# A change to a kernel

A Trainium2 kernel in raw Bass. Each change is traced through the code before it is run; then its result is given, and at the end why.

## The inputs

From the reference program:

~~~python
kernel_name = 'mk_adaln_attn_ffn_d1_seqx_r4_448bc6'
~~~

The reference program's inputs, by name, type and shape:

~~~text
x: float32 [32, 64, 1024]
itok_B_3_7: int32 [32]
itok_B_6_15: int32 [32]
L0_cond_weight: float32 [8, 1024, 1024]
L0_attn_w_qkv: float32 [3072, 1024]
L0_attn_q_ln_w: float32 [1024]
L0_attn_q_ln_b: float32 [1024]
L0_attn_k_ln_w: float32 [1024]
L0_attn_k_ln_b: float32 [1024]
L0_attn_w_out: float32 [1024, 1024]
L0_cond2_base_weight: float32 [1024, 1024]
L0_cond2_base_bias: float32 [1024]
L0_cond2_lora_A_w: float32 [32, 16, 1024]
L0_cond2_lora_B_w: float32 [32, 1024, 16]
L0_ffn_W: float32 [1024, 1024]
L0_ffn_b: float32 [1024]
L0_ffn_A: float32 [64, 1024]
L0_ffn_B: float32 [1024, 64]
L0_ffn_gate_w: float32 [4, 1024]
L0_ffn_gate_b: float32 [4]
~~~

## The kernel

This version passes the check below. Parts that the changes do not touch are left out, as marked.

~~~python
from contextlib import ExitStack
from functools import partial
import numpy as np
import concourse.bass as bass
from concourse import mybir
ALU = mybir.AluOpType
ACT = mybir.ActivationFunctionType
AX_X = mybir.AxisListType.X
F32 = mybir.dt.float32
F32R = mybir.dt.float32r
I32 = mybir.dt.int32
P = 128
MASKED = -3.0e38
# ... lines 14 to 20 stand in the diff
    B, S, D = x.shape
    E = w_cond.shape[0]
    KC = D // P
    NT = B * S // P
    PAIRS = NT // 2
    HEADS = 32
# ... lines 27 to 32 stand in the diff
    NG = gate_w.shape[0]
    AG = MAXR + NG
    R2 = 2 * RANK
    FCH = (D + AG) // 3
    FW = D + AG
    LT = B * RANK // P
    GT = KC + LT
# ... lines 40 to 52 stand in the diff
    ffn_b_rows = ffn_b.rearrange("(o p) r -> p o r", p=P)
    def dram(name, chunked):
        return nc.dram_tensor(name, (NT, P, KC, P) if chunked else (NT, P, D), F32).ap()
    xT_d = dram("xT_d", True)
    cT_d = dram("cT_d", True)
# ... lines 58 to 62 left out
    with ExitStack() as ctx:
        def sb(name, shape, dt=F32, scope=ctx):
            return scope.enter_context(nc.sbuf_tensor(name, shape, dt))
        def sem(name):
            return ctx.enter_context(nc.semaphore(name))
        def sem2(name):
            return [sem(f"{name}{u}") for u in range(2)]
        ident = sb("ident", [P, P])
        ids_sb = sb("ids_sb", [1, 2 * B], I32)
# ... lines 72 to 76 left out
        wait_pad = sb("wait_pad", [P, 1])
# ... lines 78 to 92 stand in the diff
        w0_lo = sb("w0_lo", [P, KC, D], F32R, early)
        alibi = sb("alibi", [P, HEADS, S], F32, early)
# ... lines 95 to 110 left out
        act_raw = sb("act_raw", [P, 2, KC, P])
        act_hi = sb("act_hi", [P, 2, KC, P], F32R)
        act_lo = sb("act_lo", [P, 2, KC, P], F32R)
# ... lines 114 to 144 left out
        acc = [bank("acc0"), bank("acc1")]
        wps = [bank("wps0"), bank("wps1")]
        xps = [bank(f"xps{n}") for n in range(4)]
# ... lines 148 to 162 stand in the diff
        acc_free = [sem(f"acc_free{c}") for c in range(3)]
        stats_step, var_ready, std_ready = (sem(n) for n in ("stats_step", "var_ready", "std_ready"))
        nat_ready, turned, tr_ready, tr_stored = (sem2(n) for n in ("nat_ready", "turned", "tr_ready", "tr_stored"))
        q_loaded, k_loaded, scores_done, scores_biased, max_ready, shifted, exp_ready, sum_ready, rsum_ready, probs_ready, pT_done = (
            sem(n) for n in ("q_loaded", "k_loaded", "scores_done", "scores_biased", "max_ready", "shifted",
# ... lines 168 to 179 left out
        ag_done, ag_ready, gate_step, gate_exp, a_ready, aT_done, aT_ready = (
            sem(n) for n in ("ag_done", "ag_ready", "gate_step", "gate_exp", "a_ready", "aT_done", "aT_ready"))
        from_one_pe = [*turned, *c_turned, *pT_used]
        from_one_act = [*cT_ready, *tr_ready, *pT_ready]
        from_one_dve = [*acc_free, scores_biased]
        from_one_sp = [*cT_stored, *tr_stored, *out_stored]
# ... lines 186 to 215 stand in the diff
                    main(p, 2 * j + 1, j, 1)
                    prep(p, j + 1)
                    tail(p, 2 * j, j, 0)
                    mid(p, 2 * j + 1, j, 1)
                    main(p, 2 * j + 2, j + 1, 0)
                    tail(p, 2 * j + 1, j, 1)
                    mid(p, 2 * j + 2, j + 1, 0)
# ... lines 223 to 241 left out
        def over_last(eng, main, tail):
            def pair(j):
                main(2 * j + 1, j, 1)
                tail(2 * j, j, 0)
                main(2 * j + 2, j + 1, 0)
                tail(2 * j + 1, j, 1)
# ... lines 248 to 258 left out
        def acts_in(p, i, u):
            last = GT if p == F else 2 * i + u if p == G else -1
# ... lines 261 to 269 stand in the diff
            if p < O:
                return KC * (p - 1) + b + 1
            return KC * (p - 1) + 4 * (b + 1) if p == O else KC * (p + 2) + b + 1
        block = ctx.enter_context(nc.Block())
        @block.sync
        def _(sp):
            start(sp, from_one_sp)
            sp.dma_start(ids_sb[0:1, 0:B], ids_expert.rearrange("(a n) -> a n", a=1)).then_inc(ids_in, 16)
            sp.dma_start(ids_sb[0:1, B:2 * B], ids_lora.rearrange("(a n) -> a n", a=1)).then_inc(ids_in, 16)
# ... lines 279 to 330 stand in the diff
                if isinstance(b, int) and b == KC:
                    sp.dma_start(w_raw[0:MAXR, :], ffn_a).then_inc(w_loaded, 16)
                    sp.dma_start(w_raw[MAXR:AG, :], gate_w).then_inc(w_loaded, 16)
                elif p == O:
                    for g in range(4):
                        src = w_out.rearrange("n (c g d) -> n g c d", g=4, d=DH)[bass.ds(b * P, P), g, :, :]
                        sp.dma_start(w_raw[:, g * KC * DH:(g + 1) * KC * DH].rearrange("p (c d) -> p c d", d=DH), src).then_inc(w_loaded, 16)
                else:
                    sp.dma_start(w_raw[:, :], w_rows[p][bass.ds(b * P, P), :]).then_inc(w_loaded, 16)
            def load_act(p, t, i, u):
                sp.wait_ge(act_lo_ready[u], uses(p, i))
# ... lines 342 to 350 stand in the diff
                if p == F:
# ... lines 352 to 406 left out
            def main(p, t, i, u):
                if not (isinstance(t, int) and t >= NT - 2):
                    load_act(p, t + 2, i + 1, u)
                else:
                    load_act(p + 1, u, 0, u)
                if p == V:
                    if isinstance(t, int) and t == 0:
                        for w in range(2):
                            sp.wait_ge(tr_stored[w], 16 * uses(K, 0) + 1)
                    load_qk(t, i, u)
                if p == O:
                    if isinstance(t, int) and t == 0:
                        sp.wait_ge(scores_done, 4 * NT)
                    sp.wait_ge(acc_free[1], NT * O + t)
                    sp.dma_start(aux[:, u, :], x_rows[bass.ds(t, 1), :, :].rearrange("a p d -> p (a d)")).then_inc(res_loaded[u], 16)
# ... lines 422 to 462 left out
            def tail(p, t, i, u):
                sp.wait_ge(tr_ready[u], uses(p, i) + 2)
                sp.dma_start(tr_d[p][bass.ds(t, 1), :, :, :].rearrange("a p k n -> p (a k n)"),
                               tr_sb[:, 1 if p == V else u, :, :].rearrange("p k n -> p (k n)")).then_inc(tr_stored[u], 16)
# ... lines 467 to 556 stand in the diff
                for s in range(2):
# ... lines 558 to 566 left out
            def lora_u(t, u):
# ... lines 568 to 570 left out
                for k in range(KC):
                    last = nc.tensor.matmul(xps[1][0:R2, 0:P], la_T[:, k, :], act_raw[:, u, k, :],
# ... lines 573 to 578 stand in the diff
                for w in range(2):
# ... lines 580 to 588 left out
            def score(t, i, u, step):
# ... lines 590 to 602 left out
                for c in chunks:
                    for g in (2 * half, 2 * half + 1):
                        rows = slice(DH * g, DH * g + DH)
# ... lines 606 to 632 left out
            def main(p, t, i, u):
                pe.wait_ge(act_hi_ready[u], uses(p, i) + 1)
# ... lines 635 to 640 stand in the diff
                    if p == O and isinstance(t, int) and t == 0:
                        between = partial((score, turn_early)[c], NT - 1, PAIRS - 1, 1)
                    products(p, u, c, acc[c][:, :], slice(c * 512, (c + 1) * 512), True, between).then_inc(acc_done[c][u], 1)
            def main_combine(t, i, u):
# ... lines 645 to 649 left out
                for c in range(3):
                    pe.wait_ge(acc_free[c], (NT * G if c < 2 else 0) + t + 1)
                    first, end = (max(c * FCH, min((c + 1) * FCH, AG + m * P)) for m in (n, n + 1))
# ... lines 653 to 664 left out
            def main_last(t, i, u):
# ... lines 666 to 687 left out
                for c in range(3):
                    first = AG if c == 0 else 0
# ... lines 690 to 693 left out
                if not (isinstance(t, int) and t == NT - 1):
# ... lines 695 to 700 stand in the diff
                    pe.wait_ge(v_spread, t + 1)
# ... lines 702 to 722 left out
                pe.wait_ge(tr_ready[u], uses(p, i) + 1)
# ... lines 724 to 731 stand in the diff
            before_last()
            over_last(pe, main_last, nothing)
        @block.scalar
# ... lines 735 to 800 stand in the diff
                for h in range(2):
# ... lines 802 to 808 stand in the diff
                act.wait_ge(acc_done[c][u], uses(p, i) - (uses(G, 0) if c == 2 else 0))
                nc.scalar.activation(act_hi[:, u, :, :], act_raw[:, u, :, :], ACT.Copy).then_inc(act_hi_ready[u], 1)
# ... lines 811 to 829 left out
            def main(p, t, i, u):
# ... lines 831 to 896 left out
            def mid(p, t, i, u):
# ... lines 898 to 906 left out
                for s in range(2):
                    pairs = v_bd[:, s, :, :].rearrange("p (g m) d -> p g m d", g=4)
                    for two in range(2):
                        last = nc.scalar.activation(pairs[two * S:(two + 1) * S, :, :, two * DH:(two + 1) * DH],
# ... lines 911 to 922 stand in the diff
            over_last(act, main_last, nothing)
        @block.vector
        def _(dve):
# ... lines 926 to 967 stand in the diff
                for h in range(2):
# ... lines 969 to 975 stand in the diff
# ... lines 976 to 1106 left out
            def gates(t):
# ... lines 1108 to 1128 left out
                dve.wait_ge(a_ready, 2 * t + 1)
# ... lines 1130 to 1137 stand in the diff
            before_last()
            over_last(dve, main_last, nothing)
        @block.gpsimd
        def _(pool):
# ... lines 1142 to 1148 left out
            nc.gpsimd.affine_select(out=seq_mask[:, :].rearrange("r (s n) -> r s n", s=2), in_=seq_mask[:, :].rearrange("r (s n) -> r s n", s=2),
                                    compare_op=ALU.is_ge, fill=0.0, base=0, pattern=[[-RANK, 2], [0, S]], channel_multiplier=1).then_inc(mask_ready, 1)
# ... lines 1151 to 1162 stand in the diff
            def build_alibi(part):
# ... lines 1164 to 1174 left out
                else:
                    s = part - 3
                    pool.wait_ge(alibi_step, HEADS + 3 + s)
                    rows = alibi[s * S:(s + 1) * S, :, :]
# ... lines 1179 to 1186 left out
            def main(p, t, i, u):
# ... lines 1188 to 1201 left out
            def main_combine(t, i, u):
                if t + 1 < GT:
                    split_act(G, i + u, 1 - u)
                else:
                    split_act(F, 0, 0)
# ... lines 1207 to 1215 stand in the diff
# ... lines 1216 to 1234 left out
~~~

## The check

Each version is built for the chip and then run in the instruction-level simulator with its race detector on. The run must end, and the outputs must be finite and agree with the reference within bounds. A version can fail by a data race, a semaphore race, a deadlock, NaN or inf, wrong values, a read of memory that it has not written, or a refusal by the build. The simulator fills memory that was never written with NaN and refuses most reads of bytes that still belong to an earlier tile.

## Change 1, to the kernel above

~~~diff
--- before.py
+++ after.py
@@ -14,7 +14,7 @@
 CLIP = 8.0
 LN_EPS = 1e-5
 QUARTERS = 4
-RAW_SLOTS = 8
+RAW_SLOTS = 6
 Q, K, V, O, G, F = range(6)
 def adaln_attention_ffn(nc, x, ids_expert, ids_lora, w_cond, w_qkv, q_w, q_b, k_w, k_b, w_out,
                         w_base, b_base, lora_a, lora_b, w_ffn, b_ffn, ffn_a, ffn_b, gate_w, gate_b, out):
@@ -27,6 +27,9 @@
     DH = D // HEADS
     QO = D // QUARTERS
     OB = QO // P
+    HC = KC // 2
+    PASSES = 2 * QUARTERS
+    STEPS = PASSES * NT
     RANK = lora_a.shape[1]
     N_LORA = lora_a.shape[0]
     MAXR = ffn_a.shape[0]
@@ -40,13 +43,15 @@
     ADAPTER_TILES = {2 + 2 * a: a for a in range(LT)}
     COLUMN_TILES = {t: n for n, t in enumerate(t for t in range(GT) if t not in ADAPTER_TILES)}
     assert S * 2 == P and FCH * 3 == D + AG and 4 * R2 == P and 2 * MAXR == P and NG == 4
-    assert RAW_SLOTS == KC and E * OB == 2 * RAW_SLOTS and OB == 2 and E == 8
+    assert OB == 2 and E * OB == NT and KC == 2 * HC
     assert D % 512 == 0 and NT % 2 == 0 and HEADS * S == 2048
     SCALE = float(DH) ** -0.5
     SLOPES = [float(np.float32(1.0) / np.float32(2.0) ** np.float32((h + 1) * 8.0 / HEADS)) for h in range(HEADS)]
     x_rows = x.rearrange("b s d -> (b s) d").rearrange("(t p) d -> t p d", p=P)
     out_rows = out.rearrange("b s d -> (b s) d").rearrange("(t p) d -> t p d", p=P)
-    wc_rows = w_cond.rearrange("e (q ob p) i -> q ob e p i", q=QUARTERS, p=P)
+    wc_rows = w_cond.rearrange("e (q ob p) (h i) -> q h e ob p i", q=QUARTERS, p=P, h=2)
+    wq_rows = w_qkv[0:D, :].rearrange("(o p) (h i) -> o h p i", p=P, h=2)
+    x_halves = x.rearrange("b s d -> (b s) d").rearrange("(t p) (h i) -> t h p i", p=P, h=2)
     w_rows = {Q: w_qkv[0:D, :], K: w_qkv[D:2 * D, :], V: w_qkv[2 * D:3 * D, :], O: w_out, G: w_ffn}
     base_cols = w_base.rearrange("(k p) (i n) -> i p k n", p=P, n=P)
     lora_b_rows = lora_b.rearrange("n (o p) r -> n p o r", p=P)
@@ -78,15 +83,17 @@
         seq_mask = sb("seq_mask", [R2, P])
         w_raw = sb("w_raw", [P, D])
         cond = ExitStack()
-        wc = sb("wc", [P, E, KC, 2, QO], F32R, cond)
-        c_sum = sb("c_sum", [P, 2, 2, QO], F32, cond)
-        x_in = sb("x_in", [P, 2, KC, P], F32, cond)
-        over_w = sb("over_w", [P, 2 * KC * (D + FW) + HEADS * S - 2 * E * KC * QO - 4 * QO - 2 * D], F32, cond)
-        x_tr = sb("x_tr", [P, 2, KC, P], F32, cond)
-        x_st = sb("x_st", [P, 2, KC, 2, 2, S], F32R, cond)
-        wc_raw = sb("wc_raw", [P, RAW_SLOTS, D], F32, cond)
-        c_low = sb("c_low", [S, 2, 2, QO], F32, cond)
+        wc = [sb(f"wc{h}", [P, E, HC, 2, QO], F32R, cond) for h in range(2)]
+        x_st = sb("x_st", [P, 3, HC, 2, 2, S], F32R, cond)
+        over_w = sb("over_w", [P, 2 * KC * (D + FW) + HEADS * S - 4 * E * HC * QO - 3 * HC * 2 * P], F32, cond)
+        x_in = sb("x_in", [P, 3, HC, P], F32, cond)
+        over_act = sb("over_act", [P, 5 * D - 3 * HC * P], F32, cond)
+        x_tr = sb("x_tr", [P, 3, HC, P], F32, cond)
+        c_part = sb("c_part", [P, NT, QO], F32, cond)
+        wc_raw = sb("wc_raw", [P, RAW_SLOTS, HC, P], F32, cond)
+        c_sum = sb("c_sum", [P, 2, QO], F32, cond)
         cT_sb = sb("cT_sb", [P, 2, OB, P], F32, cond)
+        c_low = sb("c_low", [S, 2 * QO], F32, cond)
         cond.close()
         early = ExitStack()
         w0_hi = sb("w0_hi", [P, KC, D], F32R, early)
@@ -148,15 +155,15 @@
         acc3 = [acc[0], acc[1], wps[0]]
         ids_in, ident_ready, cols_in, cols_scaled, consts_ready = (
             sem(n) for n in ("ids_in", "ident_ready", "cols_in", "cols_scaled", "consts_ready"))
-        x_loaded, xT_stored = sem2("x_loaded"), sem2("xT_stored")
-        x_turned, x_copied_a, x_copied_v = (sem(n) for n in ("x_turned", "x_copied_a", "x_copied_v"))
-        wc_loaded = [sem(f"wc_loaded{s}") for s in range(RAW_SLOTS)]
-        wc_turned, wc_hi_ready, wc_lo_ready = (
-            [sem(f"{n}{b}") for b in range(4)] for n in ("wc_turned", "wc_hi_ready", "wc_lo_ready"))
-        xT_loaded, xs_hi_ready, xs_lo_ready, c_low_ready, c_summed, c_ready, cpair_done, c_turned, cT_ready, cT_stored = (
-            sem2(n) for n in ("xT_loaded", "xs_hi_ready", "xs_lo_ready", "c_low_ready", "c_summed", "c_ready",
-                              "cpair_done", "c_turned", "cT_ready", "cT_stored"))
-        cfirst_done, w_loaded = sem("cfirst_done"), sem("w_loaded")
+        x_loaded, xT_stored, xT_loaded = ([sem(f"{n}{r}") for r in range(3)] for n in ("x_loaded", "xT_stored", "xT_loaded"))
+        x_turned = sem("x_turned")
+        x_copied = sem2("x_copied")
+        wc_loaded = [sem(f"wc_loaded{r}") for r in range(RAW_SLOTS)]
+        wc_turned, wc_hi_ready, wc_lo_ready = (sem(n) for n in ("wc_turned", "wc_hi_ready", "wc_lo_ready"))
+        xs_hi_ready, xs_lo_ready, cpair_done, c_low_ready, c_summed = (
+            sem(n) for n in ("xs_hi_ready", "xs_lo_ready", "cpair_done", "c_low_ready", "c_summed"))
+        c_ready, c_turned, cT_ready, cT_stored = (sem2(n) for n in ("c_ready", "c_turned", "cT_ready", "cT_stored"))
+        w_loaded = sem("w_loaded")
         w_turned, w_hi_ready, w_lo_ready = (sem2(n) for n in ("w_turned", "w_hi_ready", "w_lo_ready"))
         act_loaded, act_hi_ready, act_lo_ready = (sem2(n) for n in ("act_loaded", "act_hi_ready", "act_lo_ready"))
         acc_done = [sem2(f"acc_done{c}_") for c in range(3)]
@@ -186,30 +193,32 @@
         def start(eng, counters):
             for counter in counters:
                 eng.sem_inc(counter, 1)
-        def over_tiles(eng, main, tail):
-            def pair(j):
-                main(2 * j + 1, j, 1)
-                tail(2 * j, j, 0)
-                main(2 * j + 2, j + 1, 0)
-                tail(2 * j + 1, j, 1)
-            main(0, 0, 0)
-            with eng.Fori(0, PAIRS - 2) as j:
-                pair(j)
-            pair(PAIRS - 2)
-            main(NT - 1, PAIRS - 1, 1)
-            tail(NT - 2, PAIRS - 1, 0)
-        def over_quarters(blocks, tiles, last_tail):
-            for q in range(QUARTERS):
-                blocks(q, 0)
-                if q > 0:
-                    last_tail(q - 1)
-                blocks(q, 1)
-                tiles(q)
-            last_tail(QUARTERS - 1)
-        def banks(s):
-            return 2 * (s % 2), 2 * (s % 2) + 1
-        def turns(q, m, s):
-            return RAW_SLOTS * q + RAW_SLOTS // 2 * m + s // 2
+        def over_steps(main, tail):
+            for i in range(STEPS):
+                main(i)
+                if i >= 2 and place(i - 2)[1]:
+                    tail(i - 2)
+        def place(i):
+            n, t = divmod(i, NT)
+            return n // 2, n % 2, t, t % 2
+        def c_tiles(i):
+            q, _, t, _ = place(i)
+            return PAIRS * q + t // 2
+        def wc_blocks(i):
+            n, t = divmod(i, NT)
+            if t >= NT - 2:
+                return ()
+            first = NT * (n + 1) + (2 * t if t < 2 else t + 2)
+            return (first, first + 1) if t < 2 else (first,)
+        def wc_bank(g):
+            return (xps[0], xps[1], wps[1])[g % 3]
+        def wc_place(g):
+            n, b = divmod(g, NT)
+            if n == PASSES:
+                o, h = divmod(b, 2)
+                return tuple(w[:, HC * h:HC * (h + 1), o * P:(o + 1) * P] for w in (w0_hi, w0_lo))
+            e, ob = divmod(b, OB)
+            return tuple(wc[n % 2][:, e, :, a, ob * P:(ob + 1) * P] for a in range(2))
         def over_phases(eng, before, main, prep, tail, mid):
             for p in (Q, K, V, O):
                 def pair(j):
@@ -261,9 +270,7 @@
             adapters = sum(t % 2 == u and t <= last for t in ADAPTER_TILES)
             return 16 * (uses(p, i) + 1 + (P // RANK - 1) * adapters)
         def blocks(p, b):
-            return KC * p + b
-        def w_banks(p, b):
-            return xps[2:4] if p == Q and b % 2 else wps
+            return KC * (p - 1) + b
         def nothing(*_):
             pass
         def loads(p, b):
@@ -279,52 +286,50 @@
             with nc.allow_non_contiguous_dma(reason="layer norm weights by column"):
                 for n, col in enumerate((q_w, q_b, k_w, k_b)):
                     sp.dma_start(ln_cols[:, n, :], col.rearrange("(k p) -> p k", p=P)).then_inc(cols_in, 16)
-            def load_block(q, m, s):
-                if q == QUARTERS:
-                    sp.dma_start(wc_raw[:, s, :], w_rows[Q][s * P:(s + 1) * P, :]).then_inc(wc_loaded[s], 16)
-                else:
-                    sp.dma_start(wc_raw[:, s, :], wc_rows[q, s % OB, (RAW_SLOTS * m + s) // OB, :, :]).then_inc(wc_loaded[s], 16)
-            def load_next(q, slots):
-                for s in slots:
-                    sp.wait_ge(wc_turned[banks(s)[1]], turns(q, 1, s) + 1)
-                    load_block(q + 1, 0, s)
-            def load_x(t, u):
-                sp.dma_start(x_in[:, u, :, :].rearrange("p k n -> p (k n)"),
-                             x_rows[bass.ds(t, 1), :, :].rearrange("a p d -> p (a d)")).then_inc(x_loaded[u], 16)
-            def load_xT(q, t, i, u):
-                sp.wait_ge(xs_lo_ready[u], PAIRS * q + i)
-                sp.wait_ge(xT_stored[u], 16 * PAIRS)
-                sp.dma_start(x_tr[:, u, :, :].rearrange("p k n -> p (k n)"),
-                             xT_d[bass.ds(t, 1), :, :, :].rearrange("a p k n -> p (a k n)")).then_inc(xT_loaded[u], 16)
-            def tiles(q):
-                def main(t, j, u):
-                    last = isinstance(t, int) and t >= NT - 2
-                    if q == 0:
-                        if not last:
-                            sp.wait_ge(x_turned, t + 1)
-                            load_x(t + 2, u)
-                        sp.wait_ge(x_copied_a, t + 1)
-                        sp.wait_ge(x_copied_v, t + 1)
-                        sp.dma_start(xT_d[bass.ds(t, 1), :, :, :].rearrange("a p k n -> p (a k n)"),
-                                     x_tr[:, u, :, :].rearrange("p k n -> p (k n)")).then_inc(xT_stored[u], 16)
-                    elif not last:
-                        load_xT(q, t + 2, j + 1, u)
-                    if last and q < QUARTERS - 1:
-                        load_xT(q + 1, u, 0, u)
-                    if isinstance(t, int):
-                        load_next(q, {0: (2, 3), NT - 3: (4, 5), NT - 2: (6,), NT - 1: (7,)}[t])
-                    if q == QUARTERS - 1 and isinstance(t, int) and t == NT - 1:
-                        for w in range(2):
-                            load_act(Q, w, 0, w)
-                load_next(q, (0, 1))
-                if q == QUARTERS - 1:
+            def load_block(g):
+                if g >= NT * (PASSES + 1):
+                    return
+                n, b = divmod(g, NT)
+                if g >= RAW_SLOTS:
+                    sp.wait_ge(wc_turned, g - RAW_SLOTS + 1)
+                rows = wq_rows[b // 2, b % 2, :, :] if n == PASSES else wc_rows[n // 2, n % 2, b // OB, b % OB, :, :]
+                sp.dma_start(wc_raw[:, g % RAW_SLOTS, :, :].rearrange("p k n -> p (k n)"), rows).then_inc(wc_loaded[g % RAW_SLOTS], 16)
+            def load_x(i):
+                if i >= 3:
+                    sp.wait_ge(x_turned, i - 2)
+                _, h, t, _ = place(i)
+                sp.dma_start(x_in[:, i % 3, :, :].rearrange("p k n -> p (k n)"), x_halves[t, h, :, :]).then_inc(x_loaded[i % 3], 16)
+            def store_xT(i):
+                _, h, t, u = place(i)
+                sp.wait_ge(x_copied[u], i // 2 + 1)
+                sp.dma_start(xT_d[t, :, HC * h:HC * (h + 1), :], x_tr[:, i % 3, :, :]).then_inc(xT_stored[i % 3], 16)
+            def load_xT(i):
+                if i < 2 * NT + 3:
+                    for r in range(3):
+                        sp.wait_ge(xT_stored[r], 16 * ((i - 1 - r) // 3 if i - 3 < 2 * NT else 0))
+                sp.wait_ge(xs_lo_ready, i - 2)
+                _, h, t, _ = place(i)
+                sp.dma_start(x_tr[:, i % 3, :, :], xT_d[t, :, HC * h:HC * (h + 1), :]).then_inc(xT_loaded[i % 3], 16)
+            def store_c(i):
+                q, _, t, u = place(i)
+                sp.wait_ge(cT_ready[u], c_tiles(i) + 2)
+                sp.dma_start(cT_d[t, :, OB * q:OB * q + OB, :], cT_sb[:, u, :, :]).then_inc(cT_stored[u], 16)
+            def step(i):
+                if i + 3 < 2 * NT:
+                    load_x(i + 3)
+                if i + 2 < 2 * NT:
+                    store_xT(i + 2)
+                if 2 * NT <= i + 5 < STEPS:
+                    load_xT(i + 5)
+                for g in wc_blocks(i):
+                    load_block(g + RAW_SLOTS)
+                if i >= 3 and place(i - 3)[1]:
+                    store_c(i - 3)
+                if i == STEPS - NT:
                     load_w(K, 0)
-                over_tiles(sp, main, nothing)
-            def reload(q, m):
-                if m == 0:
-                    for s in range(RAW_SLOTS):
-                        sp.wait_ge(wc_turned[banks(s)[1]], turns(q, 0, s) + 1)
-                        load_block(q, 1, s)
+                if i == STEPS - 8:
+                    for w in range(2):
+                        load_act(Q, w, 0, w)
             def load_w(p, b):
                 if not (p == K and isinstance(b, int) and b == 0):
                     sp.wait_ge(w_turned[1], blocks(p, b))
@@ -342,9 +347,7 @@
                 if p == F and not (isinstance(t, int) and t < 2):
                     sp.wait_ge(u_done, t - 1)
                 if p == Q and isinstance(t, int) and t < 2:
-                    for w in range(2):
-                        sp.wait_ge(xs_lo_ready[w], PAIRS * QUARTERS)
-                        sp.wait_ge(cpair_done[w], PAIRS * QUARTERS)
+                    sp.wait_ge(x_turned, 2 * NT)
                     sp.wait_ge(cT_stored[u], 16 * (PAIRS * (QUARTERS - 1) + 1) + 1)
                 if p == O:
                     sp.wait_ge(tr_stored[u], 16 * (uses(V, i) + 1) + 1)
@@ -467,90 +470,96 @@
             def tail_last(t, i, u):
                 sp.wait_ge(acc_free[2], GT + t + 2)
                 sp.dma_start(out_rows[bass.ds(t, 1), :, :].rearrange("a p d -> p (a d)"), nat[:, u, :]).then_inc(out_stored[u], 16)
-            for s in range(RAW_SLOTS):
-                load_block(0, 0, s)
-            for u in range(2):
-                load_x(u, u)
-            over_quarters(reload, tiles, nothing)
+            for g in range(RAW_SLOTS):
+                load_block(g)
+                if g % 2:
+                    load_x(g // 2)
+            for g in range(RAW_SLOTS, NT + RAW_SLOTS):
+                load_block(g)
+            for i in range(2):
+                store_xT(i)
+            over_steps(step, nothing)
+            for i in range(STEPS - 3, STEPS):
+                store_c(i)
             for u in range(2):
                 sp.wait_ge(cT_stored[u], 16 * QUARTERS * PAIRS + 1)
-                sp.wait_ge(w_turned[u], KC)
             over_phases(sp, nothing, main, prep, tail, nothing)
             over_combine(sp, main_combine, tail)
             over_last(sp, main_last, tail_last)
             for u in range(2):
                 sp.wait_ge(out_stored[u], 16 * PAIRS + 1)
                 sp.wait_ge(tr_stored[u], 16 * PAIRS * 4 + 1)
-                sp.wait_ge(xT_stored[u], 16 * PAIRS)
+            for r in range(3):
+                sp.wait_ge(xT_stored[r], 16 * len(range(r, 2 * NT, 3)))
         @block.tensor
         def _(pe):
             start(pe, from_one_pe)
             pe.wait_ge(ident_ready, 2)
             pe.wait_ge(ids_in, 32)
-            def turn_x(t, i, u):
-                pe.wait_ge(x_loaded[u], 16 * i + 16)
-                if not (isinstance(t, int) and t == 0):
-                    pe.wait_ge(x_copied_a, t)
-                    pe.wait_ge(x_copied_v, t)
-                for k in range(KC):
-                    last = nc.tensor.transpose(xps[2 + k // 4][:, k % 4 * P:(k % 4 + 1) * P], x_in[:, u, k, :], ident[:, :])
+            def turn_x(i):
+                u = i % 2
+                pe.wait_ge(x_loaded[i % 3], 16 * (i // 3 + 1))
+                if i >= 2:
+                    pe.wait_ge(xs_lo_ready, i - 1)
+                    pe.wait_ge(x_copied[u], i // 2)
+                for k in range(HC):
+                    last = nc.tensor.transpose(xps[2 + u][:, k * P:(k + 1) * P], x_in[:, i % 3, k, :], ident[:, :])
                 last.then_inc(x_turned, 1)
-            def turn_blocks(q, m):
-                for s in range(RAW_SLOTS):
-                    pe.wait_ge(wc_loaded[s], 16 * (2 * q + m + 1))
-                    for h, b in enumerate(banks(s)):
-                        if not (q == 0 and isinstance(m, int) and m == 0 and s < 2):
-                            pe.wait_ge(wc_lo_ready[b], turns(q, m, s))
-                        for k in range(4):
-                            last = nc.tensor.transpose(xps[b][:, k * P:(k + 1) * P],
-                                                       wc_raw[:, s, (4 * h + k) * P:(4 * h + k + 1) * P], ident[:, :])
-                        last.then_inc(wc_turned[b], 1)
-            def turn_c(q, t, j, u):
-                pe.wait_ge(c_ready[u], PAIRS * q + j + 1)
-                pe.wait_ge(cT_ready[u], PAIRS * q + j + 1)
+            def turn_block(g):
+                pe.wait_ge(wc_loaded[g % RAW_SLOTS], 16 * (g // RAW_SLOTS + 1))
+                if g >= 3:
+                    pe.wait_ge(wc_lo_ready, g - 2)
+                for k in range(HC):
+                    last = nc.tensor.transpose(wc_bank(g)[:, k * P:(k + 1) * P], wc_raw[:, g % RAW_SLOTS, k, :], ident[:, :])
+                last.then_inc(wc_turned, 1)
+            def turn_c(i):
+                u = i % 2
+                pe.wait_ge(c_ready[u], c_tiles(i) + 1)
+                pe.wait_ge(cT_ready[u], c_tiles(i) + 1)
+                pe.wait_ge(cT_ready[1 - u], c_tiles(i) + u + 1)
                 for ob in range(OB):
-                    last = nc.tensor.transpose(wps[u][:, ob * P:(ob + 1) * P], c_sum[:, u, 0, ob * P:(ob + 1) * P], ident[:, :])
+                    last = nc.tensor.transpose(wps[0][:, u * QO + ob * P:u * QO + (ob + 1) * P], c_sum[:, u, ob * P:(ob + 1) * P], ident[:, :])
                 last.then_inc(c_turned[u], 1)
-            def tiles(q):
-                def main(t, j, u):
-                    if q == 0 and not (isinstance(t, int) and t == NT - 1):
-                        turn_x(t + 1, j + u, 1 - u)
-                    for s in range(2):
-                        e = pe.value_load(ids_sb[0:1, bass.ds(2 * t + s, 1)], min_val=0, max_val=E - 1)
-                        if s == 0:
-                            pe.wait_ge(xs_hi_ready[u], PAIRS * q + j + 1)
-                            pe.wait_ge(xs_lo_ready[u], PAIRS * q + j + 1)
-                        if not (q == 0 and isinstance(t, int) and t == 0):
-                            pe.wait_ge(c_summed[s], NT * q + t)
-                        for k in range(KC):
-                            last = nc.tensor.matmul(
-                                acc[s][:, :], x_st[:, u, k, s, :, :].rearrange("p a n -> p (a n)"),
-                                wc[:, bass.ds(e, 1), k, :, :].rearrange("p e a n -> p (e a n)"),
-                                start=(k == 0), stop=(k == KC - 1))
-                        last.then_inc(cpair_done[u] if s else cfirst_done, 1)
-                for b in range(4):
-                    pe.wait_ge(wc_lo_ready[b], turns(q + 1, 0, 0))
-                if q == 0:
-                    turn_x(0, 0, 0)
-                over_tiles(pe, main, partial(turn_c, q))
-            over_quarters(turn_blocks, tiles, lambda q: turn_c(q, NT - 1, PAIRS - 1, 1))
-            for w in range(2):
-                pe.wait_ge(cT_ready[w], QUARTERS * PAIRS + 1)
+            def expert_products(i, s):
+                _, h, t, u = place(i)
+                e = pe.value_load(ids_sb[0:1, 2 * t + s:2 * t + s + 1], min_val=0, max_val=E - 1)
+                if s == 0 and i >= 2:
+                    pe.wait_ge(c_summed, 2 * i - 2)
+                for k in range(HC):
+                    for a in range(2):
+                        last = nc.tensor.matmul(acc[u][:, s * QO:(s + 1) * QO], x_st[:, i % 3, k, s, :, :].rearrange("p a n -> p (a n)"),
+                                                wc[h][:, bass.ds(e, 1), k, a, :].rearrange("p e n -> p (e n)"),
+                                                start=(k == 0 and a == 0), stop=(k == HC - 1 and a == 1))
+                if s:
+                    last.then_inc(cpair_done, 1)
+            def step(i):
+                if i + 2 < 2 * NT:
+                    turn_x(i + 2)
+                if i % NT == 0:
+                    pe.wait_ge(wc_lo_ready, i + NT)
+                pe.wait_ge(xs_hi_ready, i + 1)
+                pe.wait_ge(xs_lo_ready, i + 1)
+                late = wc_blocks(i)
+                for s in range(2):
+                    expert_products(i, s)
+                    if s < len(late):
+                        turn_block(late[s])
+            for g in range(NT):
+                turn_block(g)
+                if g in (NT // 2, NT // 2 + 2):
+                    turn_x((g - NT // 2) // 2)
+            over_steps(step, turn_c)
+            pe.wait_ge(wc_lo_ready, NT * (PASSES + 1))
+            pe.wait_ge(c_summed, 2 * STEPS)
             def turn_w(p, b):
                 rows = AG if isinstance(b, int) and b == KC else P
                 extra = 16 if rows == AG else 0
-                if p == Q:
-                    pe.wait_ge(wc_loaded[b], 16 * (2 * QUARTERS + 1))
-                else:
-                    pe.wait_ge(w_loaded, 16 * loads(p, b) + extra)
-                raw = wc_raw[:, b, :] if p == Q else w_raw[0:rows, :]
+                pe.wait_ge(w_loaded, 16 * loads(p, b) + extra)
+                raw = w_raw[0:rows, :]
                 for h in range(2):
-                    if p != Q:
-                        pe.wait_ge(w_lo_ready[h], blocks(p, b))
-                    elif b >= 2:
-                        pe.wait_ge(w_lo_ready[h], b - 1)
+                    pe.wait_ge(w_lo_ready[h], blocks(p, b))
                     for k in range(4):
-                        last = nc.tensor.transpose(w_banks(p, b)[h][:, k * P:k * P + rows],
+                        last = nc.tensor.transpose(wps[h][:, k * P:k * P + rows],
                                                    raw[:, (4 * h + k) * P:(4 * h + k + 1) * P], ident[0:rows, 0:rows])
                     last.then_inc(w_turned[h], 1)
             def lora_a_in(t):
@@ -573,6 +582,8 @@
                                             start=(k == 0), stop=(k == KC - 1))
                 last.then_inc(u_done, 1)
             def before(p):
+                if p == Q:
+                    return
                 for h in range(2):
                     pe.wait_ge(w_lo_ready[h], blocks(p + 1, 1 if p == G else 0))
             def turn_ffn_b():
@@ -635,6 +646,9 @@
                 pe.wait_ge(act_lo_ready[u], uses(p, i) + 1)
                 for c in range(2):
                     pe.wait_ge(acc_free[c], NT * p + t + 1)
+                    if p == Q and isinstance(t, int) and t == 0 and c == 1:
+                        turn_c(STEPS - 2)
+                        turn_c(STEPS - 1)
                     between = nothing
                     if p == V and not (isinstance(t, int) and t == 0):
                         between = partial((score, turn_early)[c], t - 1, i + u - 1, 1 - u)
@@ -695,6 +709,9 @@
                     pe.wait_ge(act_loaded[1 - u], acts_in(F, i + u, 1 - u))
                     lora_u(t + 1, 1 - u)
             def prep(p, b):
+                if p == Q and isinstance(b, int) and b == 0:
+                    for w in range(2):
+                        pe.wait_ge(cT_ready[w], QUARTERS * PAIRS + 1)
                 turn_w(p + 1, b)
             def tail(p, t, i, u):
                 if p == V:
@@ -724,8 +741,6 @@
                 for k in range(KC):
                     last = nc.tensor.transpose(xps[(a, b)[k // 4]][:, k % 4 * P:(k % 4 + 1) * P], nat[:, u, k * P:(k + 1) * P], ident[:, :])
                 last.then_inc(turned[u], 1)
-            for b in range(KC):
-                turn_w(Q, b)
             over_phases(pe, before, main, prep, tail, nothing)
             before(G)
             over_combine(pe, main_combine, tail)
@@ -735,66 +750,52 @@
         def _(act):
             start(act, from_one_act)
             act.wait_ge(consts_ready, 1)
-            def copy_c(q, t, j, u):
-                act.wait_ge(c_turned[u], PAIRS * q + j + 2)
-                act.wait_ge(cT_stored[u], 16 * (PAIRS * q + j) + 1)
-                nc.scalar.activation(cT_sb[:, u, :, :].rearrange("p o n -> p (o n)"), wps[u][:, 0:QO], ACT.Copy).then_inc(cT_ready[u], 1)
-            def store_c(q, t, j, u):
-                act.wait_ge(cT_ready[u], PAIRS * q + j + 2)
-                act.dma_start(cT_d[bass.ds(t, 1), :, OB * q:OB * q + OB, :].rearrange("a p k n -> p (a k n)"),
-                              cT_sb[:, u, :, :].rearrange("p k n -> p (k n)")).then_inc(cT_stored[u], 16)
-            def close_c(q, t, j, u):
-                copy_c(q, t, j, u)
-                store_c(q, t, j, u)
-            def copy_blocks(q, m):
-                if q > 0 and m == 0:
-                    for w in range(2):
-                        act.wait_ge(cpair_done[w], PAIRS * q)
-                for s in range(RAW_SLOTS):
-                    for h, b in enumerate(banks(s)):
-                        act.wait_ge(wc_turned[b], turns(q, m, s) + 1)
-                        nc.scalar.activation(wc[:, 4 * m + s // OB, 4 * h:4 * h + 4, 0, s % OB * P:(s % OB + 1) * P],
-                                             xps[b][:, :].rearrange("p (k n) -> p k n", k=4), ACT.Copy).then_inc(wc_hi_ready[b], 1)
-            def tiles(q):
-                def copy_x(t, i, u):
-                    act.wait_ge(x_turned, t + 1)
-                    if not (isinstance(t, int) and t < 2):
-                        act.wait_ge(xs_lo_ready[u], i)
-                        act.wait_ge(xT_stored[u], 16 * i)
-                    nc.scalar.activation(x_tr[:, u, 0:4, :].rearrange("p k n -> p (k n)"), xps[2][:, :], ACT.Copy).then_inc(x_copied_a, 1)
-                def split_hi(q, t, i, u):
-                    if q == 0:
-                        copy_x(t, i, u)
-                        act.wait_ge(x_copied_a, t + 1)
-                        act.wait_ge(x_copied_v, t + 1)
-                    else:
-                        act.wait_ge(xT_loaded[u], 16 * (PAIRS * (q - 1) + i + 1))
-                    if not (q == 0 and isinstance(t, int) and t < 2):
-                        act.wait_ge(cpair_done[u], PAIRS * q + i)
-                    nc.scalar.activation(x_st[:, u, :, :, 0, :], x_tr[:, u, :, :].rearrange("p k (s n) -> p k s n", s=2),
-                                         ACT.Copy).then_inc(xs_hi_ready[u], 1)
-                def main(t, j, u):
-                    if not (isinstance(t, int) and t == NT - 1):
-                        split_hi(q, t + 1, j + u, 1 - u)
-                    elif q < QUARTERS - 1:
-                        split_hi(q + 1, 0, 0, 0)
-                    for s in range(2):
-                        if s:
-                            act.wait_ge(cpair_done[u], PAIRS * q + j + 1)
-                        else:
-                            act.wait_ge(cfirst_done, NT * q + t + 1)
-                        if not (q == 0 and isinstance(t, int) and t == 0):
-                            act.wait_ge(c_summed[s], NT * q + t)
-                        nc.scalar.activation(c_low[:, s, :, :].rearrange("p a n -> p (a n)"), acc[s][S:P, :], ACT.Copy).then_inc(c_low_ready[s], 1)
-                if q == 0:
-                    split_hi(0, 0, 0, 0)
-                over_tiles(act, main, partial(close_c, q))
+            def copy_c(i):
+                u = i % 2
+                act.wait_ge(c_turned[u], c_tiles(i) + 2)
+                act.wait_ge(cT_stored[u], 16 * c_tiles(i) + 1)
+                nc.scalar.activation(cT_sb[:, u, :, :].rearrange("p o n -> p (o n)"), wps[0][:, u * QO:(u + 1) * QO], ACT.Copy).then_inc(cT_ready[u], 1)
+            def block_hi(g):
+                n, b = divmod(g, NT)
+                act.wait_ge(wc_turned, g + 1)
+                if n >= 2 and b == 0:
+                    act.wait_ge(cpair_done, NT * (n - 1))
+                nc.scalar.activation(wc_place(g)[0], wc_bank(g)[:, :].rearrange("p (k n) -> p k n", k=HC), ACT.Copy).then_inc(wc_hi_ready, 1)
+            def x_hi(i):
+                u = i % 2
+                if i < 2 * NT:
+                    act.wait_ge(x_turned, i + 1)
+                    src = xps[2 + u][:, :].rearrange("p (k s n) -> p k s n", s=2, n=S)
+                else:
+                    act.wait_ge(xT_loaded[i % 3], 16 * len(range(2 * NT + (i - 2 * NT) % 3, i + 1, 3)))
+                    src = x_tr[:, i % 3, :, :].rearrange("p k (s n) -> p k s n", s=2)
+                if i >= 3:
+                    act.wait_ge(cpair_done, i - 2)
+                nc.scalar.activation(x_st[:, i % 3, :, :, 0, :], src, ACT.Copy).then_inc(xs_hi_ready, 1)
+                if i < 2 * NT and u == 0:
+                    if i >= 3:
+                        act.wait_ge(xT_stored[i % 3], 16 * (i // 3))
+                    nc.scalar.activation(x_tr[:, i % 3, :, :].rearrange("p k n -> p (k n)"), xps[2][:, :], ACT.Copy).then_inc(x_copied[0], 1)
+            def low_half(i):
+                u = i % 2
+                act.wait_ge(cpair_done, i + 1)
+                if i >= 1:
+                    act.wait_ge(c_summed, 2 * i)
+                nc.scalar.activation(c_low[:, :], acc[u][S:P, :], ACT.Copy).then_inc(c_low_ready, 1)
+            def step(i):
+                if i + 2 < STEPS:
+                    x_hi(i + 2)
+                late = wc_blocks(i)
+                for g in late[:1]:
+                    block_hi(g)
+                low_half(i)
+                for g in late[1:]:
+                    block_hi(g)
+                if i == STEPS - 3:
+                    split_act(Q, 0, 0, 0)
             def split_w(p, b):
                 last_block = isinstance(b, int) and b == KC
                 n, off = (AG, 0) if last_block else (P, AG if p == G else 0)
-                if p == Q and b == 0:
-                    for w in range(2):
-                        act.wait_ge(cpair_done[w], PAIRS * QUARTERS)
                 if isinstance(b, int) and b == 0 and p >= 1:
                     for w in range(2):
                         act.wait_ge(acc_done[1][w], uses(p - 1, 0))
@@ -802,7 +803,7 @@
                     act.wait_ge(w_turned[h], blocks(p, b) + 1)
                     cols = slice(0, AG) if last_block else bass.ds(off + b * P, P)
                     nc.scalar.activation(w_hi[p][:, 4 * h:4 * h + 4, cols],
-                                         w_banks(p, b)[h][:, :].rearrange("p (k n) -> p k n", k=4)[:, :, 0:n], ACT.Copy).then_inc(w_hi_ready[h], 1)
+                                         wps[h][:, :].rearrange("p (k n) -> p k n", k=4)[:, :, 0:n], ACT.Copy).then_inc(w_hi_ready[h], 1)
             def split_act(p, t, i, u):
                 act.wait_ge(act_loaded[u], acts_in(p, i, u))
                 c = 2 if p == F or p == G and not (isinstance(i, int) and i == 0) else 1
@@ -911,12 +912,13 @@
                                                     heads[s * S:(s + 1) * S, :, :, two, :], ACT.Copy)
                 last.then_inc(v_spread, 1)
             act.wait_ge(cols_scaled, 1)
-            over_quarters(copy_blocks, tiles, lambda q: close_c(q, NT - 1, PAIRS - 1, 1))
-            for w in range(2):
-                act.wait_ge(cpair_done[w], QUARTERS * PAIRS)
-            split_act(Q, 0, 0, 0)
-            for b in range(KC):
-                split_w(Q, b)
+            for g in range(NT):
+                block_hi(g)
+                if g in (NT // 2, NT // 2 + 2):
+                    x_hi((g - NT // 2) // 2)
+            over_steps(step, copy_c)
+            for i in range(STEPS - 2, STEPS):
+                copy_c(i)
             over_phases(act, nothing, main, prep, tail, mid)
             over_combine(act, main_combine, tail)
             before_last()
@@ -926,42 +928,57 @@
             start(dve, from_one_dve)
             dve.wait_ge(cols_in, 64)
             nc.vector.tensor_scalar(ln_cols[:, 0:2, :], ln_cols[:, 0:2, :], SCALE, None, ALU.mult).then_inc(cols_scaled, 1)
-            def copy_blocks(q, m):
-                for s in range(RAW_SLOTS):
-                    for h, b in enumerate(banks(s)):
-                        dve.wait_ge(wc_hi_ready[b], turns(q, m, s) + 1)
-                        hi, lo = (wc[:, 4 * m + s // OB, 4 * h:4 * h + 4, a, s % OB * P:(s % OB + 1) * P] for a in range(2))
-                        nc.vector.tensor_tensor(lo, xps[b][:, :].rearrange("p (k n) -> p k n", k=4),
-                                                hi.bitcast(F32), ALU.subtract).then_inc(wc_lo_ready[b], 1)
-            def tiles(q):
-                def copy_x(t, i, u):
-                    dve.wait_ge(x_turned, t + 1)
-                    if not (isinstance(t, int) and t < 2):
-                        dve.wait_ge(xs_hi_ready[u], i)
-                        dve.wait_ge(xs_lo_ready[u], i)
-                        dve.wait_ge(xT_stored[u], 16 * i)
-                    nc.vector.tensor_copy(x_tr[:, u, 4:8, :].rearrange("p k n -> p (k n)"), xps[3][:, :]).then_inc(x_copied_v, 1)
-                def split_lo(q, t, i, u):
-                    if q == 0:
-                        copy_x(t, i, u)
-                        dve.wait_ge(x_copied_v, t + 1)
-                    dve.wait_ge(xs_hi_ready[u], PAIRS * q + i + 1)
-                    nc.vector.tensor_tensor(x_st[:, u, :, :, 1, :], x_tr[:, u, :, :].rearrange("p k (s n) -> p k s n", s=2),
-                                            x_st[:, u, :, :, 0, :].bitcast(F32), ALU.subtract).then_inc(xs_lo_ready[u], 1)
-                def main(t, j, u):
-                    if not (isinstance(t, int) and t == NT - 1):
-                        split_lo(q, t + 1, j + u, 1 - u)
-                    elif q < QUARTERS - 1:
-                        split_lo(q + 1, 0, 0, 0)
-                    for s in range(2):
-                        dve.wait_ge(c_low_ready[s], NT * q + t + 1)
-                        dve.wait_ge(c_turned[u], PAIRS * q + j + 1)
-                        nc.vector.tensor_tensor(c_sum[s * S:(s + 1) * S, u, :, :].rearrange("p a n -> p (a n)"), acc[s][0:S, :],
-                                                c_low[:, s, :, :].rearrange("p a n -> p (a n)"), ALU.add).then_inc(c_summed[s], 1)
-                if q == 0:
-                    split_lo(0, 0, 0, 0)
-                over_tiles(dve, main, nothing)
-            over_quarters(copy_blocks, tiles, nothing)
+            def block_lo(g):
+                dve.wait_ge(wc_hi_ready, g + 1)
+                hi, lo = wc_place(g)
+                nc.vector.tensor_tensor(lo, wc_bank(g)[:, :].rearrange("p (k n) -> p k n", k=HC), hi.bitcast(F32), ALU.subtract).then_inc(wc_lo_ready, 1)
+            def x_lo(i):
+                u = i % 2
+                dve.wait_ge(xs_hi_ready, i + 1)
+                if i < 2 * NT:
+                    if u == 0:
+                        dve.wait_ge(x_copied[0], i // 2 + 1)
+                    src = xps[2 + u][:, :].rearrange("p (k s n) -> p k s n", s=2, n=S)
+                else:
+                    src = x_tr[:, i % 3, :, :].rearrange("p k (s n) -> p k s n", s=2)
+                nc.vector.tensor_tensor(x_st[:, i % 3, :, :, 1, :], src, x_st[:, i % 3, :, :, 0, :].bitcast(F32), ALU.subtract).then_inc(xs_lo_ready, 1)
+                if i < 2 * NT and u == 1:
+                    if i >= 3:
+                        dve.wait_ge(xT_stored[i % 3], 16 * (i // 3))
+                    nc.vector.tensor_copy(x_tr[:, i % 3, :, :].rearrange("p k n -> p (k n)"), xps[3][:, :]).then_inc(x_copied[1], 1)
+            def add_halves(i, s):
+                q, h, t, u = place(i)
+                dve.wait_ge(c_low_ready, i + 1)
+                if h:
+                    dve.wait_ge(c_turned[u], c_tiles(i) + 1)
+                    dst = c_sum[s * S:(s + 1) * S, u, :]
+                else:
+                    if q:
+                        dve.wait_ge(c_ready[u], c_tiles(i) - PAIRS + 1)
+                    dst = c_part[s * S:(s + 1) * S, t, :]
+                nc.vector.tensor_tensor(dst, acc[u][0:S, s * QO:(s + 1) * QO], c_low[:, s * QO:(s + 1) * QO], ALU.add).then_inc(c_summed, 1)
+            def first_act_lo():
+                dve.wait_ge(act_hi_ready[0], 1)
+                nc.vector.tensor_tensor(act_lo[:, 0, :, :], act_raw[:, 0, :, :], act_hi[:, 0, :, :].bitcast(F32), ALU.subtract).then_inc(act_lo_ready[0], 1)
+            def step(i):
+                if i + 2 < STEPS:
+                    x_lo(i + 2)
+                late = wc_blocks(i)
+                for g in late[:1]:
+                    block_lo(g)
+                for s in range(2):
+                    add_halves(i, s)
+                for g in late[1:]:
+                    block_lo(g)
+                if i == STEPS - 2:
+                    first_act_lo()
+            for g in range(NT):
+                block_lo(g)
+                if g in (NT // 2, NT // 2 + 2):
+                    x_lo((g - NT // 2) // 2)
+            over_steps(step, nothing)
+            for w in range(2):
+                dve.wait_ge(c_ready[w], QUARTERS * PAIRS)
             def split_w(p, b):
                 last_block = isinstance(b, int) and b == KC
                 n, off = (AG, 0) if last_block else (P, AG if p == G else 0)
@@ -969,7 +986,7 @@
                     dve.wait_ge(w_hi_ready[h], blocks(p, b) + 1)
                     cols = slice(0, AG) if last_block else bass.ds(off + b * P, P)
                     nc.vector.tensor_tensor(w_lo[p][:, 4 * h:4 * h + 4, cols],
-                                            w_banks(p, b)[h][:, :].rearrange("p (k n) -> p k n", k=4)[:, :, 0:n],
+                                            wps[h][:, :].rearrange("p (k n) -> p k n", k=4)[:, :, 0:n],
                                             w_hi[p][:, 4 * h:4 * h + 4, cols].bitcast(F32), ALU.subtract).then_inc(w_lo_ready[h], 1)
             def clip_v(t, i, u, c):
                 if not (isinstance(t, int) and t == 0):
@@ -1130,8 +1147,6 @@
                 nc.vector.tensor_tensor(a_parts[:, 1, :].bitcast(F32R), a_msk[:, :], a_parts[:, 0, :], ALU.subtract).then_inc(a_ready, 1)
             def prep(p, b):
                 split_w(p + 1, b)
-            for b in range(KC):
-                split_w(Q, b)
             over_phases(dve, nothing, main, prep, nothing, nothing)
             dve.wait_ge(mask_ready, 3)
             over_combine(dve, main_combine, nothing)
@@ -1151,12 +1166,13 @@
             pool.wait_ge(mask_ready, 2)
             nc.gpsimd.affine_select(out=seq_mask[:, :].rearrange("r (s n) -> r s n", s=2), in_=seq_mask[:, :].rearrange("r (s n) -> r s n", s=2),
                                     compare_op=ALU.is_ge, fill=0.0, base=RANK - 1, pattern=[[RANK, 2], [0, S]], channel_multiplier=-1).then_inc(mask_ready, 1)
-            for q in range(QUARTERS):
-                def main(t, j, u):
-                    for s in range(2):
-                        pool.wait_ge(c_summed[s], NT * q + t + 1)
-                    nc.gpsimd.tensor_tensor(c_sum[:, u, 0, :], c_sum[:, u, 0, :], c_sum[:, u, 1, :], ALU.add).then_inc(c_ready[u], 1)
-                over_tiles(pool, main, nothing)
+            def add_parts(i):
+                q, h, t, u = place(i)
+                if not h:
+                    return
+                pool.wait_ge(c_summed, 2 * i + 2)
+                nc.gpsimd.tensor_tensor(c_sum[:, u, :], c_sum[:, u, :], c_part[:, t, :], ALU.add).then_inc(c_ready[u], 1)
+            over_steps(add_parts, nothing)
             def split_act(p, i, u):
                 pool.wait_ge(act_hi_ready[u], uses(p, i) + 1)
                 nc.gpsimd.tensor_tensor(act_lo[:, u, :, :], act_raw[:, u, :, :], act_hi[:, u, :, :].bitcast(F32), ALU.subtract).then_inc(act_lo_ready[u], 1)
@@ -1207,9 +1223,7 @@
             def main_last(t, i, u):
                 if not (isinstance(t, int) and t == NT - 1):
                     split_act(F, i + u, 1 - u)
-            for w in range(2):
-                pool.wait_ge(cpair_done[w], QUARTERS * PAIRS)
-            split_act(Q, 0, 0)
+            pool.wait_ge(xs_lo_ready, STEPS)
             over_phases(pool, nothing, main, nothing, nothing, nothing)
             over_combine(pool, main_combine, nothing)
             over_last(pool, main_last, nothing)
~~~

### Trace

1. Hunks in order. Constants: D=1024, KC=8, HC=4, NT=16, PAIRS=8, QO=256, OB=2, PASSES=8, STEPS=128.
   - `RAW_SLOTS` 8→6; the DRAM views `wc_rows`, `wq_rows`, `x_halves` are half-width.
   - SBUF: `wc` becomes two buffers; `x_st`, `x_in`, `x_tr` get three slots; `c_part` is new; `c_sum`, `c_low`, `wc_raw` are resized.
   - Semaphores: `x_loaded`, `xT_stored`, `xT_loaded` are per slot of three; `wc_*`, `xs_*`, `cpair_done`, `c_summed` are single.
   - Walkers: `over_steps`, `place`, `wc_blocks`, `wc_bank`, `wc_place`; `blocks` shifts by one phase and `w_banks` goes.
   - SP: new loads and stores; `load_w` and `load_act` are issued early. `load_act` drops its `xs_lo_ready` and `cpair_done` waits.
   - PE: new turns and products, with the last two `turn_c` inside `main` of Q. ACT and DVE: new splits; DVE makes the first `act_lo`. Pool: `add_parts`.

2. Space. `wc` is 2·8·4·2·256 = 32768 words and `x_st` is 3072, and `over_w` subtracts exactly these. `x_in`+`over_act` = 5·D, which is `act_raw`, `act_hi` and `act_lo[:,0]`. From there on the old chain used 15872 words and the new one 5120+10240 = 15360. The region shrinks.

3. Are weight blocks in step? `wc_blocks` gives offsets 0,1 at t=0, then 2,3 at t=1, then 4..15 for t=2..13: 16 per pass, rising. `load_block(g)` waits `wc_turned` ≥ g-5, which frees slot g%6. `turn_block` waits `wc_lo_ready, g - 2`, so g-3 has left the shared bank. `block_hi` for n=2 waits `cpair_done` ≥ 16, so pass 0 has finished with `wc[0]`. For n=8 it waits ≥ 112, passes 0 to 6, and the target `w0_hi`/`w0_lo` is exactly `wc[0]` (16384 words), which pass 7 does not read. Closed.

4. Products. Both s share bank `acc[u]` in columns 0-255 and 256-511, each starting with `start=(k == 0 and a == 0)`. The Trainium skill says a first matmul clears has_written over the whole bank but not the data. The s=0 group has ended by then, so its sum stays. PE waits `c_summed, 2 * i - 2`, the adds of step i-2. ACT reads rows 64-127, and DVE follows on `c_low_ready, i + 1`. No bank clash.

5. x in the first 32 steps. `turn_x(i)` waits `xs_lo_ready, i - 1` and `x_copied[u], i // 2`, so step i-2 has left `xps[2+u]`. For u=0 DVE waits `x_copied[0]` before reading that bank; for u=1 DVE copies after its own subtraction. `x_st` slot i%3 waits `cpair_done, i - 2`. Closed by these counts.

6. `x_tr` has three slots. A copy for i≥3 waits `xT_stored[i % 3], 16 * (i // 3)`: at i=5 that is 16, store 2 having finished; at i=29 it is 144, stores 2..26 (nine). Right for the copies.

7. From i=32 the slots are refilled by `load_xT`. Does it wait for the last store out of the slot? Load 32 goes to slot 2, last used by step 29. The wait is `16 * ((i - 1 - r) // 3 ...)`. For i=32: r=0 gives 31//3=10, r=1 gives 30//3=10, r=2 gives 29//3=9. Slot 2's stores are 2,5,...,26,29, which is ten. The wait of 144 is met after store 26 and leaves store 29 out.

8. Is store 29 ordered by anything else? SP step 27 runs `load_x(30)`, then `store_xT(29)`, then `load_xT(32)`. The store waits `x_copied[1]` ≥ 15 and is issued reading `x_tr[:, 2]`. Next come the three waits above and `xs_lo_ready` ≥ 30, which says DVE has done the subtraction of step 29, work that precedes the copy the store already waited for. Nothing waits for the store itself. The load then writes `x_tr[:, 2]`.

9. Same for the next two. Load 33 to slot 0: r=0 gives 32//3=10, but stores 0..30 are eleven. Load 34 to slot 1: r=1 gives 32//3=10, but 1..31 are eleven. From i=35 the slot's last access is a load, read by ACT and DVE and covered by `xs_lo_ready, i - 2`. So exactly three refills lack the order.

10. Does issue from one engine save it? The Trainium skill (DMA page) says that a DMA's placing on the same engine or queue is no substitute for its completion semaphore, and that nothing orders DMAs across the 16 engines. Within one engine's queue descriptors start in order, but reads and writes run on separate sides, and the store's reads are known finished only once a later descriptor completes, which says nothing of when the load's write lands. The store reading `x_tr` slot 2 and the load writing it are therefore unordered. The DRAM side is safe: load 32 reads what store 0 wrote, long since waited for.

11. Remaining places. c path: `c_part` rewrite waits `c_ready[u]` ≥ 8(q-1)+t/2+1, and `c_sum` waits `c_turned`. `turn_c` shares `wps[0]` and waits on both `cT_ready` counters; for 127 it needs `cT_ready[0]` ≥ 33, given by `copy_c(126)`, which waits only on `c_turned` and store 124. No cycle. `load_act` at step 120 needs `cT_stored` ≥ 401, from `store_c(112)` and `store_c(113)`, issued at steps 115 and 116.

12. Later handover: PE waits `wc_lo_ready` 144 and `c_summed` 256; Pool waits `xs_lo_ready` 128 before writing `act_lo[:,1]`, which lies over `x_tr`. The shifted `blocks` gives K block 0 a wait of 0 and `before(K)` a wait of 8, matching K's eight blocks. Which later buffers lie over `c_sum` is left out and not judged.

13. Weighing: no build fault, cycle or wrong index shows before step 27. There the refill of `x_tr` slot 2 is issued with store 29 possibly still reading it, on every schedule without an ordering wait, and again for slots 0 and 1. A race detector that follows semaphores should report it. The remaining chance of a pass is that same-queue DMAs are taken as ordered. The forecast is a data race on `x_tr`.

Verdict before the run: it fails with a data race (chance of passing: 22 in 100).

### Result

The version passed the check. It also gave the right result on a Trainium2 chip.

## Why change 1 passed

A near version failed with a data race:

~~~text
PsumBankConflict: PSUM bank conflict (core 0): DVE READ(xps2) and the earlier Activation READ(xps2) both use PSUM bank 6, partitions 0-31, and nothing orders them: the earlier instruction is Activation instruction #11 and engine DVE is only synchronized with Activation instructions through #10.
Prior Instruction I-24800 : ACT Activation out=[dt.float32@x_tr_set:[[1536, 128], [1, 512]]] in=[dt.float32@xps2_set:[[512, 128], [1, 512]], 0, 1, 0] func=ActivationFunctionType.Copy  update:S[x_copied0]++1
[cut]
~~~

From that version to this one (the hunks that bear on the fault; 15 others are left out):

~~~diff
--- before.py
+++ after.py
@@ -933,4 +937,6 @@
                 dve.wait_ge(xs_hi_ready, i + 1)
                 if i < 2 * NT:
+                    if u == 0:
+                        dve.wait_ge(x_copied[0], i // 2 + 1)
                     src = xps[2 + u][:, :].rearrange("p (k s n) -> p k s n", s=2, n=S)
                 else:
~~~

The near version shows where this could most easily have broken. In `x_hi`, for even steps below 32, ACT reads `xps[2]` twice. The split increments `xs_hi_ready`; the later copy into `x_tr` increments `x_copied[0]`.

A DVE wait on `xs_hi_ready` alone covers only the first read. The message says this: DVE is synchronized with Activation instructions through #10, while the copy, I-24800 with `update:S[x_copied0]++1`, is #11. Both reads use bank 6. The message rejects two reads, and the Trainium skill (PSUM page) agrees that two engines on one bank and quadrant collide, reads included.

This version adds `dve.wait_ge(x_copied[0], i // 2 + 1)` under `if u == 0`. No start increment is given to `x_copied`, so step 0 needs 1 and step 30 needs 16, exactly the copies made. Odd steps need no such wait, because DVE makes the `xps[3]` copy itself, after its own subtraction.

The refill of `x_tr` also holds, likely by ring order. Store 29 and load 32 are both issued by SP over the same 128 partitions, so by the skill's DMA page each partition's two transfers fall to one engine, whose reads start in order. The load's write follows its own read, which follows the store's read.

The trace in hindsight. Steps 7 to 9 count correctly: `(i - 1 - r) // 3` covers stores up to i-4 and omits store i-3. Step 10 went wrong in calling the pair unordered. It applied the skill's warning about a DMA that reads what an earlier DMA writes to the opposite case, a write after a read.

The same page says an earlier descriptor has finished reading when a later one completes, and that descriptors start in order. The printed code shows one issuer, SP, and equal 128-partition shapes. ACT and DVE, which lack that queue order, do wait for store i-3 through `16 * (i // 3)`.

Step 10 called the DRAM side safe after checking load 32 alone. Load 63 reads what store 31 wrote with no direct wait. Load 34 is issued after that store; its strongly ordered increment, waited for by `x_hi(34)`, reaches load 63 through `xs_lo_ready`.

Step 5 closed the near version's fault correctly. Step 1 has one slip that bears on nothing later: among the `wc_*` semaphores it calls single, `wc_loaded` is a list with one semaphore for each of the `RAW_SLOTS`, and only `wc_turned`, `wc_hi_ready` and `wc_lo_ready` are single.

To carry over. When an engine reads a PSUM bank twice, check that the next engine waits for an increment that covers the last read. Before calling two plain `dma_start` copies issued by SP racing over a buffer, separate a write after a read on that one queue with the same partition split from a read after a write, which needs a waited completion semaphore, such as the write's own or, as for store 31 here, that of a later DMA on the same queue with the same split.
